# A change to a kernel

A Trainium2 kernel in raw Bass. Each change is traced through the code before it is run; then its result is given, and at the end why.

## The inputs

From the reference program:

~~~python
kernel_name = 'mk_vit_tower_d2_tok_img1024_r4_3e6fa6'
~~~

The reference program's inputs, by name, type and shape:

~~~text
x: float32 [16, 3, 112, 112]
L0_tok_W: float32 [256, 768]
L0_attn_Wq: float32 [256, 256]
L0_attn_Wk: float32 [256, 256]
L0_attn_Wv: float32 [256, 256]
L0_attn_Wb: float32 [256, 4]
L0_attn_conv_q: float32 [4, 256]
L0_attn_conv_k: float32 [4, 256]
L0_attn_conv_v: float32 [4, 256]
L0_attn_g_rms: float32 [64]
L0_attn_Wo: float32 [256, 256]
L0_attn_ln_g: float32 [256]
L0_attn_ln_b: float32 [256]
L0_ffn_wr: float32 [256, 8]
L0_ffn_br: float32 [8]
L0_ffn_w1: float32 [8, 256, 1024]
L0_ffn_b1: float32 [8, 1024]
L0_ffn_w2: float32 [8, 1024, 256]
L0_ffn_b2: float32 [8, 256]
L1_attn_norm_in_w: float32 [256]
L1_attn_conv_w: float32 [256, 1, 4]
L1_attn_conv_b: float32 [256]
L1_attn_q_w: float32 [256, 1024]
L1_attn_k_w: float32 [256, 1024]
L1_attn_v_w: float32 [256, 1024]
L1_attn_out_w: float32 [1024, 256]
L1_attn_alpha_w: float32 [256, 1024]
L1_attn_alpha_b: float32 [1024]
L1_attn_beta_w: float32 [256, 16]
L1_attn_beta_b: float32 [16]
L1_attn_head_norm_w: float32 [16, 64]
L1_attn_u1_w: float32 [256, 64]
L1_attn_u1_b: float32 [64]
L1_attn_u2_w: float32 [64, 256]
L1_attn_u2_b: float32 [256]
L1_attn_ff_norm_w: float32 [256]
L1_attn_ff_w1: float32 [256, 1024]
L1_attn_ff_w3: float32 [256, 1024]
L1_attn_ff_w2: float32 [1024, 256]
L1_ffn_w1: float32 [1024, 256]
L1_ffn_b1: float32 [1024]
L1_ffn_w2: float32 [256, 1024]
L1_ffn_b2: float32 [256]
~~~

## The kernel

This version passes the check below. Parts that the changes do not touch are left out, as marked.

~~~python
import concourse.bass as bass
from concourse import mybir
from contextlib import ExitStack
F32 = mybir.dt.float32
BF16 = mybir.dt.bfloat16
I32 = mybir.dt.int32
E4M3 = mybir.dt.float8e4
E5M10 = mybir.dt.float16
ALU = mybir.AluOpType
ACT = mybir.ActivationFunctionType
AX = mybir.AxisListType
P = 128
B, T, TP = 16, 49, 64
D, KT = 256, 2
BP, HB = B // 2, B // 2
HN = HB * T
# ... lines 17 to 19 left out
TAPS = 4
# ... lines 21 to 28 left out
for _name, _n in (("convq", 8), ("convk", 8), ("convv", 8), ("g_rms", 1), ("ln_g", 2), ("ln_b", 2),
                  ("norm_in", 2), ("conv_w", 8), ("conv_b", 2), ("alpha_b", 8), ("head_norm", 8),
# ... lines 31 to 35 left out
for _name, _n in (("mean", P), ("pick", 62), ("ident", P), ("tie", E), ("eps5", 1), ("eps6", 1), ("eps11", 1),
# ... lines 37 to 45 left out
def tower(nc, patches, tok_w, qkv0_w, wo0, small_w, moe_w1, moe_w2, moe_b1, moe_b2, rows, params, consts, masks,
          qka_w, v_w, out_w, u2_w, ff_w13, ff_w2, ffn_w1, ffn_w2, out):
    ctx = ExitStack()
    with ctx:
        def sb(name, cols, dt=F32):
            return ctx.enter_context(nc.sbuf_tensor(name, [P, cols], dt))
        def sem(name):
            return ctx.enter_context(nc.semaphore(name))
# ... lines 54 to 61 left out
        Y = sb("Y", KT * B * TP)[:, :].rearrange("p (k b t) -> p k b t", k=KT, b=B)
        work = sb("work", 4 * B * TP)
        WK = work[:, :].rearrange("p (s b t) -> p s b t", s=4, b=B)
        XC, SQ = WK[:, 0:2], WK[:, 2:4]
        sd = sb("sd", 2 * HN)[:, :].rearrange("p (n b t) -> p n b t", n=2, b=HB)
# ... lines 67 to 80 left out
        def at(off, n):
            assert off + n <= AR, (off, n)
            return arena[:, off:off + n]
        PS = ctx.enter_context(nc.psum_tensor("PS", [P, 8, 512], F32))
        def bank(i, p=slice(0, P)):
            return PS[p, i, 0:HN].rearrange("p (b t) -> p b t", b=HB)
        def c(name):
            return con[:, CON[name][0]:CON[name][0] + CON[name][1]]
        def mask(name):
            return msk[:, MASK[name][0]:MASK[name][0] + MASK[name][1]]
        def pcol(name, j=0, p=slice(0, P)):
            return par[p, PAR[name][0] + j:PAR[name][0] + j + 1]
        def half(x, n, t0=0):
            if len(x.shape) == 3:
                return x[:, HB * n:HB * n + HB, t0:t0 + T]
            return x[:, :, HB * n:HB * n + HB, t0:t0 + T]
        def over(x, k):
            return x.unsqueeze(1).broadcast_to([x.shape[0], k] + list(x.shape[1:]))
# ... lines 99 to 127 left out
        MW2 = [w[:, 2048:4096].rearrange("p (f n) -> p f n", f=FT) for w in MW]
        MB1 = [at(18592 + 8 * i, 8) for i in range(NW)]
        MB2 = [at(18592 + 8 * NW + D * i, D) for i in range(NW)]
        ZR = at(24608, NT * D)
        AP1 = at(0, H1 * BP * 2 * T).rearrange("p (h b c t) -> p h b c t", h=H1, b=BP, c=2)
        A1, PT1 = AP1[:, :, :, 0], AP1[:, :, :, 1]
        W1 = at(12544, BP * H1 * DH).rearrange("p (b n) -> p b n", b=BP)
        OT1 = at(0, FT * B * T).rearrange("p (k b t) -> p k b t", k=FT, b=B)
        S0 = 12544 + 8192
# ... lines 137 to 142 stand in the diff
        K_SET = [at(S0 + 4 * BT * i, BT).rearrange("p (b t) -> p b t", b=B) for i in range(NSET)]
        KQ_SET = [at(S0 + 4 * BT * i + BT, 2 * BT).rearrange("p (c b t) -> p c b t", c=2, b=B) for i in range(NSET)]
        FIRST_SET = [at(S0 + 4 * BT * i, 3 * BT).rearrange("p (x n) -> p x n", x=3)[:, 0:3:2] for i in range(NSET)]
        DECAY_SET = [at(S0 + 4 * BT * i + 3 * BT, BT).rearrange("p (b t) -> p b t", b=B) for i in range(NSET)]
        VW = work[:, 2 * big:4 * big].rearrange("p (k n) -> p k n", k=KT)
        OW = at(S0 + 8200 + 6272, FT * D).rearrange("p (f n) -> p f n", f=FT)
        GW = [at(S0 + 12800 + i * KT * 3 * P, KT * 3 * P).rearrange("p (k c n) -> p k c n", k=KT, c=3) for i in range(2)]
        FW13 = at(S0, KT * 2 * 1024).rearrange("p (k c n) -> p k c n", k=KT, c=2)
        FW2 = at(S0 + 4096, FT * D).rearrange("p (f n) -> p f n", f=FT)
# ... lines 152 to 160 left out
        loads = {n: sem("loaded_" + n) for n in (
            "patches0", "patches1", "patches2", "patches3", "patches4", "patches5", "consts", "qkv0", "wo0", "v1", "out_w", "ff13", "ff2", "ffn1", "ffn2")}
        w_loaded = [sem(f"expert_loaded{i}") for i in range(NW)]
        g_loaded = [sem(f"heads_loaded{i}") for i in range(2)]
        out_stored = sem("out_stored")
        zeroed = sem("zeroed")
        fill_ready = sem("fill_ready")
        def spin(n, i):
            for _ in range(n):
                nc.tensor.matmul(PS[:, i, 0:2 * P], fill[:, 0:P], fill, start=True, stop=True)
        def table_ahead(func):
            nc.scalar.activation(sd[:, 1, HB - 1, T - 1:T], fill[:, 0:1], func)
        class Norm:
            s = {n: sem("norm_" + n) for n in
# ... lines 175 to 177 left out
            twin_rooted, twin_inverted, twin_spread = [sem("twin_" + x) for x in ("rooted", "inverted", "spread")]
            count, centres = 0, 0
            def __init__(self, src, dst, eps, center=True, twin=False):
                self.twin, self.spread_bank = twin, 5 if twin else 2
# ... lines 182 to 185 left out
            def pe(self, pe, wait, spare, n_spin=16):
                spin(n_spin, spare)
                if self.center:
                    for n in range(2):
                        wait(pe, n)
                        for k in range(KT):
                            m = nc.tensor.matmul(bank(n), c("mean"), half(self.src[:, k], n),
                                                 start=(k == 0), stop=(k == KT - 1))
                        m.then_inc(self.s["mean_summed"], 1)
                if self.center:
                    spin(10, 7)
                for n in range(2):
                    pe.wait_ge(self.s["squared"], self.v + n + 1)
                    for k in range(KT):
                        for q in range(4):
                            b = HB * n + 2 * q
                            m = nc.tensor.matmul(
                                PS[32 * q:32 * q + 32, 2 + n, 0:2 * T].rearrange("p (b t) -> p b t", b=2),
                                c("mean")[:, 0:32], SQ[:, k, b:b + 2, 0:T], start=(k == 0), stop=(k == KT - 1))
                    m.then_inc(self.s["var_summed"], 1)
                spin(4, 7)
                if self.twin:
                    for n in range(2):
                        pe.wait_ge(self.twin_inverted, n + 1)
                        self.spread_out(n, self.twin_quarters[n]).then_inc(self.twin_spread, 1)
# ... lines 211 to 217 stand in the diff
                                         c("ident")[:, 32 * q:32 * q + 1].broadcast_to([P, P]), quarters,
                                         start=True, stop=True)
                return m
            def act(self, act, wait=None):
                for n in range(2):
                    if wait is not None:
                        wait(act, n)
                    if self.center:
                        act.wait_ge(self.s["centred"], self.vc + n + 1)
                    nc.scalar.activation(half(SQ, n), half(XC if self.center else self.src, n),
                                         ACT.Square).then_inc(self.s["squared"], 1)
                for n in range(2):
                    act.wait_ge(self.s["var_summed"], self.v + n + 1)
                    if self.twin:
                        nc.scalar.activation(self.twin_quarters[n],
                                             PS[:, 2 + n, 0:2 * T].rearrange("p (b t) -> p b t", b=2), ACT.Sqrt,
                                             bias=c("eps11"), scale=1.0 + 1e-6).then_inc(self.twin_rooted, 1)
                    nc.scalar.activation(self.quarters[n],
                                         PS[:, 2 + n, 0:2 * T].rearrange("p (b t) -> p b t", b=2), ACT.Sqrt,
                                         bias=c(self.eps)).then_inc(self.s["rooted"], 1)
            def dve_center(self, dve):
                if self.center:
                    for n in range(2):
                        dve.wait_ge(self.s["mean_summed"], self.vc + n + 1)
                        nc.vector.tensor_tensor(half(XC, n), half(self.src, n), over(bank(n), KT),
# ... lines 243 to 247 left out
            def spread(self, dve, n):
                dve.wait_ge(self.s["spread"], self.v + n + 1)
                return bank(self.spread_bank + n)
            def dve(self, dve):
                self.dve_center(dve)
                self.dve_invert(dve)
                for n in range(2):
                    nc.vector.tensor_tensor(half(self.dst, n), half(XC, n), over(self.spread(dve, n), KT),
                                            ALU.mult).then_inc(self.s["done"], 1)
        def conv(dve, dst, src, name, c0, bias, s, base):
            nc.vector.tensor_scalar(dst, src[:, :, 3:52], pcol(name, c0 + 3), bias, ALU.mult,
                                    *(() if bias is None else (ALU.add,))).then_inc(s, 1)
            for i, j in enumerate((2, 1, 0)):
                dve.wait_ge(s, base + i + 1)
                nc.vector.scalar_tensor_tensor(dst, src[:, :, j:j + T], pcol(name, c0 + j), dst,
                                               ALU.mult, ALU.add).then_inc(s, 1)
        class Delta:
            s = {n: sem("delta_" + n) for n in (
# ... lines 266 to 307 left out
            def pe_sums(self, pe, bank_):
                for m_ in range(4):
                    m = nc.tensor.transpose(PS[:, bank_, m_ * P:(m_ + 1) * P],
                                            ss[:, 2 * m_:2 * m_ + 2].rearrange("p b t -> p (b t)"), c("ident"))
                m.then_inc(self.s["sums_turned"], 1)
            def pe_cols(self, pe, bank_):
                self.wait(pe, "lengths", self.n_lengths)
                nc.tensor.transpose(PS[0:self.S, bank_, 0:P], beta_kk[:, 0:self.S], c("ident"))
                nc.tensor.transpose(PS[0:self.S, bank_, P:2 * P], beta_k[:, 0:self.S], c("ident")) \
                    .then_inc(self.s["cols_turned"], 1)
            def pe_rows(self, pe, g):
                if g >= 4:
                    self.wait(pe, "rows_in", g - 3)
                for r in range(4):
                    m = nc.tensor.transpose(PS[0:self.S, g % 4, r * P:(r + 1) * P],
                                            self.Am[:, :, 1 + 4 * g + r], c("ident"))
                m.then_inc(self.s["turned_in"], 1)
            def dve_lengths(self, dve):
# ... lines 326 to 330 left out
                steps += [
                    lambda: nc.vector.scalar_tensor_tensor(q_eps[:, 0:S], r[:, 0], self.eps, r[:, 0],
                                                           ALU.mult, ALU.mult),
                    lambda: nc.vector.reciprocal(inv_k[:, 0:S], r[:, 1]),
                    lambda: nc.vector.tensor_tensor(beta_k[:, 0:S], beta_tok[:, 0:S], inv_k[:, 0:S], ALU.mult),
                    lambda: nc.vector.tensor_tensor(beta_kk[:, 0:S], beta_k[:, 0:S], inv_k[:, 0:S], ALU.mult),
                    lambda: nc.vector.tensor_scalar(inv_k[:, 0:S], inv_k[:, 0:S], c("second"), None, ALU.mult)]
                for i, step in enumerate(steps):
# ... lines 339 to 347 left out
            def dve_solve(self, dve):
# ... lines 349 to 352 left out
                for g in range(self.NGI):
# ... lines 354 to 356 left out
                    nc.vector.tensor_tensor(
                        self.NS[:, t - BL * k:t - BL * k + 4, :, BL * k:BL * k + nj],
                        PS[0:S, g % 4, :].rearrange("p (r c i) -> p r c i", r=4, c=2)[:, :, :, BL * k:BL * k + nj],
                        bt[:, t:t + 4].broadcast_to([S, 4, 2, nj]), ALU.mult).then_inc(self.s["rows_in"], 1)
# ... lines 361 to 365 left out
                for i in range(BL - 1):
# ... lines 367 to 370 left out
                    nc.vector.tensor_tensor(
                        tmp, self.NS4[:, i + 1:BL, :, i:i + 1].broadcast_to([S, n, 4, i + 1]),
                        self.TS4[:, i:i + 1, :, 0:i + 1].broadcast_to([S, n, 4, i + 1]), ALU.mult) \
# ... lines 374 to 384 left out
            def pe_out(self, pe, ahead=None):
                S = self.S
                for g, (t0, t1) in enumerate(GROUPS):
# ... lines 388 to 392 left out
                    for k in range(2):
                        for r in range(t1 - t0):
                            m = nc.tensor.transpose(PS[:, 2 * (g % 2) + k, r * S:(r + 1) * S],
                                                    self.window(t0 + r, k), c("ident")[0:S, 0:S])
                    m.then_inc(self.s["turned_out"], 1)
            def act_roots(self, act, bank_):
                S = self.S
                self.wait(act, "sums_turned", 1)
                for i in range(2):
                    nc.scalar.activation(
                        root[:, i * S:(i + 1) * S].rearrange("p (h n m) -> p n m h", h=self.nh, n=2),
                        PS[:, bank_, :].rearrange("p (m k n h) -> p k n m h", m=4, k=2, n=2)[:, i, :, :, 0:self.nh],
                        ACT.Sqrt, bias=self.root_bias).then_inc(self.s["rooted"], 1)
# ... lines 406 to 409 left out
            def act_out(self, act, g):
# ... lines 411 to 413 left out
                for k, name in enumerate(("first", "second")):
# ... lines 415 to 426 left out
            def pe_apply(self, pe, between=None):
                n = self.nh // 2
                def turn(j):
                    self.wait(pe, "y_done", j + 1)
                    for q_ in range(2):
                        if j >= 2:
                            self.wait(pe, "y_kept", 2 * (j - 2) + q_ + 1)
                        for b in range(4):
                            m = nc.tensor.transpose(PS[:, 2 * (j % 2) + q_, b * P:(b + 1) * P],
                                                    self.W[:, 4 * q_ + b, j * P:(j + 1) * P], c("ident"))
# ... lines 437 to 486 left out
                def project(f):
                    self.wait(pe, "y_kept", 2 * (f + 1))
                    for u in (0, 2, 1, 3):
                        m = nc.tensor.matmul(bank(4 + u), self.OW[:, f, (u // 2) * P:(u // 2 + 1) * P],
                                             half(self.OT[:, f], u % 2), start=(f == 0), stop=(f == n - 1))
# ... lines 492 to 557 left out
            def dve_apply(self, dve):
                for i in range(1, self.nh + 9):
                    h = i - 1
                    if h < self.nh:
# ... lines 562 to 564 left out
                        nc.vector.tensor_tensor(
                            self.ZT[h % 2], PS[:, 2 + h % 2, :].rearrange("p (b v) -> p b v", b=BP),
                            inv_k[:, h * BP:(h + 1) * BP].unsqueeze(2).broadcast_to([P, BP, DH]),
                            ALU.mult).then_inc(self.s["z_kept"], 1)
# ... lines 569 to 574 left out
                    if 0 <= h < self.nh and h % 2:
# ... lines 576 to 581 left out
                        nc.vector.scalar_tensor_tensor(v, v, 1.0 / DH, self.sums(q_eps, g), ALU.mult, ALU.add) \
# ... lines 583 to 586 left out
            def dve_scale(self, dve, j):
# ... lines 588 to 592 left out
                nc.vector.tensor_tensor(y, y, self.sums(y_var, j).unsqueeze(3).broadcast_to([P, BP, 2, DH]),
                                        ALU.mult).then_inc(self.s["y_done"], 1)
        class WideDelta(Delta):
# ... lines 596 to 605 left out
            def block(self, cc, k):
                s_ = 2 * cc + k
                return slice(32 * s_, 32 * s_ + 32), slice(TP * cc, TP * cc + TP), \
                    c("ident")[TP * cc:TP * cc + TP, TP * cc + BL * k:TP * cc + BL * k + BL]
            def pool_clear(self, pool):
                nc.gpsimd.memset(TS0, 0.0).then_inc(self.s["unit"], 1)
            def pe_cols(self, pe, bank_):
                self.wait(pe, "lengths", self.n_lengths)
                for cc in range(2):
                    for k in range(2):
                        o, r, one_block = self.block(cc, k)
                        for i, x in enumerate((beta_kk, beta_k)):
# ... lines 618 to 634 left out
            def dve_solve(self, dve):
                self.wait(dve, "lengths", self.n_lengths + 1)
                nj = BL - 1
                for n, t in enumerate((slice(1, self.HALF), slice(self.HALF, BL))):
# ... lines 639 to 641 left out
                    nc.vector.tensor_tensor(
                        self.NSw[:, t, 0:nj],
                        PS[:, n, a:a + rows_ * BL].rearrange("p (t j) -> p t j", j=BL)[:, :, 0:nj],
                        self.cols[:, 0, t].unsqueeze(2).broadcast_to([P, rows_, nj]), ALU.mult) \
# ... lines 646 to 650 left out
                for i in range(BL - 1):
# ... lines 652 to 655 left out
                    nc.vector.tensor_tensor(
                        tmp, self.NSw[:, i + 1:BL, i:i + 1].broadcast_to([P, n, i + 1]),
                        self.TSw[:, i:i + 1, BL:BL + i + 1].broadcast_to([P, n, i + 1]), ALU.mult) \
# ... lines 659 to 662 left out
            def pe_out(self, pe):
                S = self.S
                for g, (t0, t1) in enumerate(GROUPS):
# ... lines 666 to 668 left out
                    for r in range(t1 - t0):
                        for cc in range(2):
                            for k in range(2):
                                t = t0 + r
                                if BL * k + t < T:
                                    o, q_, _ = self.block(cc, k)
                                    m = nc.tensor.matmul(PS[q_, 2 * (g % 2) + k, r * S:(r + 1) * S],
                                                         self.TSw[o, t, BL * (1 - k):BL * (1 - k) + TP],
                                                         c("ident")[o, o], start=True, stop=True)
                    m.then_inc(self.s["turned_out"], 1)
        tok_mm, tok_kept = sem("tok_mm"), sem("tok_kept")
        ln_a = Norm(H, X, "eps5")
        proj0, proj0_kept = sem("proj0"), sem("proj0_kept")
        beta0_mm, beta0_kept = sem("beta0_mm"), sem("beta0_kept")
        conv0, silu0 = sem("conv0"), sem("silu0")
        qk_sq, qk_sum, qk_done = [sem("qk0_" + x) for x in ("squared", "summed", "kept")]
        v0_turned, v0_kept = sem("v0_turned"), sem("v0_kept")
        pairs0_mm, pairs0_kept = sem("pairs0_mm"), sem("pairs0_kept")
        delta0 = WideDelta(None, H0, A0, PT0, W0, U0, D0, OT0, None, None, c("eps6"), None, 1e-5,
                       lambda j: pcol("g_rms"), WO0)
        wo_kept = sem("wo_kept")
        ln_b = Norm(Y, Y, "eps5")
        aff, res0 = sem("ln_affine"), sem("residual0")
        ln_c = Norm(H, X, "eps5")
        sc_mm, sc_step, ranks_mm, x_turned, x_kept, cleared, scattered = [sem("route_" + x) for x in (
            "scores", "step", "ranks", "turned", "x_kept", "cleared", "scattered")]
        gathered = [sem(f"answers_gathered{i}") for i in range(BP // 2)]
        stored = [sem(f"answers_stored{i}") for i in range(2)]
        xs_loaded = [sem(f"rows_loaded{i}") for i in range(NT)]
        xt_mm, xt_kept, up_mm, gelu, down_mm, y_kept, y_turned, moe_res = [
            sem("moe_" + x) for x in ("rows_turned", "rows_kept", "up", "gelu", "down", "kept",
# ... lines 700 to 705 stand in the diff
            sem("level_" + x) for x in ("mm", "kept", "kept_act", "moving", "keys", "ends")]
        delta1 = Delta(delta0, H1, A1, PT1, W1, U1, D1, OT1, NS1, TS1, 0.0, 1e-6, 1e-6,
                       lambda j: pcol("head_norm", j), OW)
        gate_mm, gate_act = sem("gate_mm"), sem("gate_act")
        ow_kept = sem("ow_kept")
        rms_ff = Norm(X, None, "eps6", center=False)
        rff = sem("rms_ff_out")
        ff_mm, ff_silu, ff_g, ff_down, ff_res = [sem("ff_" + x) for x in ("mm", "silu", "gated", "down", "res")]
        ln_e = Norm(H, X, "eps5")
        wq_kept, bq_step, l_mm, l_quant, l_down, l_kept, fin = [
            sem("ffn_" + x) for x in ("wq", "bq", "mm", "quantized", "down", "kept", "fin")]
# ... lines 717 to 745 left out
        def place_of(part):
            return {gk: i for i, gk in enumerate([gk for gk in order if part(*gk)])}
        kept_by_dve = place_of(lambda g, k: k <= 3)
        kept_by_act = place_of(lambda g, k: k >= 4)
        moving_of = {}
        for _g, _k in order:
            if _k == 0 or 1 <= _k <= 5:
                moving_of[_g, _k + (_k > 0)] = len(moving_of)
        keys_of = place_of(lambda g, k: k >= 2)
        ends_of = place_of(lambda g, k: 2 <= k <= 5)
        def pieces(x, tau):
            if x == 1 and tau < LAG:
# ... lines 758 to 764 stand in the diff
                    piece[_p] = len(piece)
        summed = {}
        for _g, _k in order:
            if _k == 0:
                summed[_g] = len(summed)
        def one(x):
            return x.rearrange("e p n -> (e p) n") if len(x.shape) == 3 else \
                x.rearrange("e p k n -> (e p) k n") if len(x.shape) == 4 else x
        def pick(g):
# ... lines 774 to 777 left out
        def rep_b(x):
            return x.unsqueeze(1).broadcast_to([P, BP, E])
# ... lines 780 to 785 left out
        route = [
            lambda: tt(sc[:, 0], PS[:, 4, 0:BP * E].rearrange("p (b e) -> p b e", b=BP), rep_b(br_rows), ALU.add),
            lambda: nc.vector.tensor_reduce(scm[:, 0], sc[:, 0], AX.X, ALU.max),
            lambda: tt(sc[:, 1], sc[:, 0], scm[:, 0].unsqueeze(2).broadcast_to([P, BP, E]), ALU.is_equal),
            lambda: tt(sc[:, 2], sc[:, 1], rep_b(c("tie")), ALU.mult),
            lambda: nc.vector.tensor_reduce(scm[:, 1], sc[:, 2], AX.X, ALU.max),
            lambda: tt(sc[:, 3], sc[:, 2], scm[:, 1].unsqueeze(2).broadcast_to([P, BP, E]), ALU.is_equal),
            lambda: ts(sc[:, 3], sc[:, 3], c("valid"), None, ALU.mult),
# ... lines 794 to 798 left out
        route += [
            lambda: tt(c7, sc[:, 5, BP - 1].unsqueeze(2).broadcast_to([P, E, 7]),
                       c("sizes").unsqueeze(1).broadcast_to([P, E, 7]), ALU.is_gt),
            lambda: nc.vector.tensor_reduce(n_tiles, c7, AX.X, ALU.add),
            lambda: nc.vector.tensor_tensor_scan(tiles_upto, c("ones")[:, 0:E], n_tiles, 0.0, ALU.mult, ALU.add),
            lambda: tt(base, tiles_upto, n_tiles, ALU.subtract),
            lambda: ts(base, base, float(P), None, ALU.mult),
            lambda: tt(sc[:, 4], sc[:, 4], sc[:, 5], ALU.add),
            lambda: tt(sc[:, 4], sc[:, 4], rep_b(base), ALU.add),
            lambda: tt(sc[:, 4], sc[:, 4], sc[:, 3], ALU.mult),
            lambda: nc.vector.tensor_reduce(scm[:, 5], sc[:, 4], AX.X, ALU.add),
            lambda: ts(scm[:, 5], scm[:, 5], 1.0, c("valid"), ALU.subtract, ALU.mult),
# ... lines 811 to 813 left out
            lambda: tt(c14, c("tiles").unsqueeze(2).broadcast_to([P, NT, E]),
                       tiles_upto.unsqueeze(1).broadcast_to([P, NT, E]), ALU.is_ge),
# ... lines 816 to 825 left out
        def _(sp):
# ... lines 827 to 863 left out
            for g in range(2, FT):
                sp.wait_ge(g_mm, piece[g - 2, 5] + 1)
# ... lines 866 to 874 left out
            for v in range(4):
                k, n = v // 2, v % 2
                sp.wait_ge(fin, v + 1)
                sp.dma_start(out[k * P:(k + 1) * P].rearrange("d b t -> d (b t)")[:, n * HN:(n + 1) * HN],
                             RES[:, k, HB * n:HB * n + HB].rearrange("p b t -> p (b t)")).then_inc(out_stored, 16)
            sp.wait_ge(out_stored, 64)
        @block.gpsimd
        def _(pool):
            nc.gpsimd.memset(ZR, 0.0).then_inc(zeroed, 1)
            for x in (CV, KQ, VF):
                nc.gpsimd.memset(x, 0.0).then_inc(zeroed, 1)
            for x in (X, Y, ss, A0, PT0):
                nc.gpsimd.memset(x, 0.0).then_inc(zeroed, 1)
            pool.wait_ge(proj0, 12)
            pool.wait_ge(cleared, 16)
# ... lines 890 to 895 stand in the diff
                pool.wait_ge(x_kept, b + 1)
                pool.indirect_dma_start(by_expert, bass.IndirectOffsetOnAxis(scatter_row[:, b:b + 1], 0),
                                        XTOK[:, b], None).then_inc(scattered, 16)
            for i in range(2):
                pool.wait_ge(stored[i], 16 * NT // 2)
            for b in range(BP):
                pool.indirect_dma_start(YG[:, b], None, answers,
                                        bass.IndirectOffsetOnAxis(gather_row[:, b:b + 1], 0)) \
                    .then_inc(gathered[b // 2], 16)
            pool.wait_ge(moe_res, BP)
            nc.gpsimd.memset(at(0, H1 * BP * 2 * T), 0.0).then_inc(zeroed, 1)
            def older_keys(g, k):
# ... lines 908 to 916 left out
                if h == 32:
                    nc.gpsimd.tensor_tensor(K[:, :, 0:1], K[:, :, 0:1], ends[:, :, 16:17], ALU.mult).then_inc(lv_keys, 1)
                    return
                n = 2 if h == 16 else 48 // h
                kb, eb = blocks(K, q)[:, :, 0:n], blocks(ends, q)
                older, end = kb[:, :, :, 0], eb[:, :, 0:n, 1, q - 1:q]
                if q == 1:
                    older, end = older[:, :, :, 0], end[:, :, :, 0]
                else:
                    end = end.broadcast_to([P, B, n, q])
                nc.gpsimd.tensor_tensor(older, older, end, ALU.mult).then_inc(lv_keys, 1)
# ... lines 928 to 934 stand in the diff
                        g, k = at_step(x, tau)
                        if 1 <= k <= 5:
                            older_keys(g, k + 1)
                if tau == TURNED:
                    pool.wait_ge(lv_mm, unit[FT - NSET + 1, 6] + 1)
                    delta1.pool_clear(pool)
            delta1.pool_apply(pool)
        @block.scalar
        def _(act):
# ... lines 944 to 946 left out
            for i, u in enumerate((0, 2, 1, 3)):
                act.wait_ge(tok_mm, i + 1)
                nc.scalar.activation(half(H[:, u // 2], u % 2), bank(u), ACT.Copy).then_inc(tok_kept, 1)
            ln_a.act(act)
            act.wait_ge(zeroed, 2)
            for u in range(12):
                act.wait_ge(proj0, u + 1)
                nc.scalar.activation(CV[:, u // 2, HB * (u % 2):HB * (u % 2) + HB, 3:52], bank(4 + u % 4),
# ... lines 955 to 960 left out
            for j in range(6):
                act.wait_ge(conv0, 4 * (j + 1))
                x = dst0[j][:, :, 0:T]
                nc.scalar.activation(x, x, ACT.Silu).then_inc(silu0, 1)
# ... lines 965 to 976 left out
                nc.scalar.activation(XTOK[:, b], PS[:, b % 4, 0:D], ACT.Copy).then_inc(x_kept, 1)
            for j in range(NT):
                act.wait_ge(w_loaded[j % NW], 64 * (j // NW + 1))
                if j >= 2:
                    act.wait_ge(down_mm, j - 1)
                for f in range(FT):
                    if f % 4 == 0:
                        act.wait_ge(up_mm, 2 * j + f // 4 + 1)
                    nc.scalar.activation(G[:, j % 2, f], PS[:, 4 + 2 * (j % 2) + f // 4, (f % 4) * P:(f % 4 + 1) * P],
# ... lines 986 to 994 stand in the diff
                act.wait_ge(v1_mm, u + 1)
                nc.scalar.activation(W1[:, b, n * 512:(n + 1) * 512], PS[:, value_bank(u), :], ACT.Copy).then_inc(v1_kept, 1)
            def keep_piece(g, u):
                cc, n = u // 2, u % 2
                dst = (KQ_SET[g % NSET][:, 1], K_SET[g % NSET], DECAY_SET[g % NSET])[cc]
                src = bank(piece[g, u] % 3)
                if u == 0:
                    if g >= NSET:
                        act.wait_ge(lv_mm, unit[g - NSET, 6] + 1)
                    if g >= 2:
                        act.wait_ge(g_sum, summed[g - 2] + 1)
                act.wait_ge(g_mm, piece[g, u] + 1)
                if cc < 2:
                    nc.scalar.activation(half(dst, n), src, ACT.Copy).then_inc(g_copied, 1)
                    nc.scalar.activation(half(WK[:, 2 * (g % 2) + cc], n), src, ACT.Square).then_inc(g_kept, 1)
                else:
                    nc.scalar.activation(half(dst, n), src, ACT.Sigmoid, bias=pcol("alpha_b", g)).then_inc(g_kept, 1)
            def keep_level(g, k):
# ... lines 1013 to 1015 left out
                dst = AP1[:, 2 * g:2 * g + 2].rearrange("p h b c t -> p h (b c) t")
                for cc in range(2):
                    o = TP * cc
                    if k == 4:
                        for n in range(3):
                            m = nc.scalar.activation(dst[o:o + 9 + 16 * n, :, :, 9 + 16 * n:17 + 16 * n],
                                                     src[o:o + 9 + 16 * n, :, :, 8 * n:8 * n + 8], ACT.Copy)
                    elif k == 6:
                        m = nc.scalar.activation(dst[o:o + 17, :, :, 17:T], src[o:o + 17], ACT.Copy)
                    else:
# ... lines 1026 to 1032 stand in the diff
                    if at_step(x, tau) is not None:
                        g, k = at_step(x, tau)
                        if k >= 5:
                            act.wait_ge(lv_act, kept_by_act[g, k - 1] + 1)
                        if k >= 4:
                            keep_level(g, k)
                    for g, u in pieces(x, tau):
                        keep_piece(g, u)
                if tau == TURNED:
# ... lines 1042 to 1044 left out
                if tau == TURNED + 1:
                    for n in range(2):
                        act.wait_ge(gate_mm, n + 1)
                        nc.scalar.activation(sd[0:DH, n], bank(1 + n, slice(0, DH)), ACT.Silu,
                                             bias=pcol("u1_b", 0, slice(0, DH))).then_inc(gate_act, 1)
                if 0 <= tau - TURNED - 1 < V_TAIL:
                    keep_value(tau - TURNED - 1)
            def keep_gate(u):
                act.wait_ge(gate_mm, 3 + u)
                nc.scalar.activation(half(Y[:, u // 2], u % 2), bank(4 + u), ACT.Sigmoid,
                                     bias=pcol("u2_b", u // 2)).then_inc(gate_act, 1)
# ... lines 1056 to 1072 left out
            for f in range(FT):
                for n in range(2):
# ... lines 1075 to 1077 left out
                    nc.scalar.activation(G1[:, f % 3, n * HN:(n + 1) * HN], PS[:, 4 + 2 * n, 0:HN], ACT.Silu) \
# ... lines 1079 to 1081 left out
            for f in range(FT):
# ... lines 1083 to 1085 left out
                nc.scalar.activation(HQ[:, f % 4].rearrange("p (n x) -> p n x", n=2),
                                     PS[:, 4 + 2 * (f % 2):6 + 2 * (f % 2), 0:HN], ACT.Relu,
                                     bias=pcol("ffn_b1", f), saturate=False).then_inc(l_quant, 1)
            act.wait_ge(bq_step, 2)
            for v in range(4):
                k, n = v // 2, v % 2
                act.wait_ge(l_down, FT + v)
                nc.scalar.activation(YQ[:, k, HB * n:HB * n + HB], bank(v), ACT.Identity,
                                     bias=pcol("ffn_b2", k)).then_inc(l_kept, 1)
        @block.tensor
        def _(pe):
            pe.wait_ge(fill_ready, 2)
            spin(16, 7)
# ... lines 1099 to 1108 left out
            for u in range(12):
# ... lines 1110 to 1113 left out
                for k in range(KT):
                    m = nc.tensor.matmul(bank(4 + u % 4), QW[:, k, j * P:(j + 1) * P], half(X[:, k], n),
# ... lines 1116 to 1126 left out
            for g in range(2):
                for cc in range(2):
                    for n in range(2):
                        m = nc.tensor.matmul(bank(4, lengths_rows(cc, n)), pick(g), half(WK[:, 2 * cc + g], n),
# ... lines 1131 to 1134 left out
            for b in range(BP):
                if b >= 4:
                    pe.wait_ge(v0_kept, b - 3)
                for k in range(KT):
                    m = nc.tensor.transpose(PS[:, b % 4, k * P:(k + 1) * P],
                                            VF[:, k, 2 * b:2 * b + 2].rearrange("p b t -> p (b t)"), c("ident"))
# ... lines 1141 to 1174 left out
            for b in range(BP):
                if b >= 4:
                    pe.wait_ge(x_kept, b - 3)
                for k in range(KT):
                    m = nc.tensor.transpose(PS[:, b % 4, k * P:(k + 1) * P],
                                            X[:, k, 2 * b:2 * b + 2].rearrange("p b t -> p (b t)"), c("ident"))
                m.then_inc(x_turned, 1)
            pe.wait_ge(sc_step, 7)
            for i, name in enumerate(("upto_rows", "ones")):
# ... lines 1184 to 1187 left out
            def turn(j):
# ... lines 1189 to 1191 left out
                for k in range(KT):
                    m = nc.tensor.transpose(PS[:, j % 2, k * P:(k + 1) * P], XS[:, j, k * P:(k + 1) * P], c("ident"))
# ... lines 1194 to 1214 left out
            spin(60, 7)
# ... lines 1216 to 1221 left out
                if j:
                    down(j - 1)
            down(NT - 1)
            for b in range(BP):
                if b % 2 == 0:
                    pe.wait_ge(gathered[b // 2], 32)
                if b >= 4:
                    pe.wait_ge(moe_res, b - 3)
                for k in range(KT):
# ... lines 1231 to 1238 stand in the diff
                if i >= 3:
                    pe.wait_ge(g_kept, i - 2)
                for k in range(KT):
                    m = nc.tensor.matmul(bank(i % 3), GW[g % 2][:, k, u // 2], half(Y[:, k], u % 2),
                                         start=(k == 0), stop=(k == KT - 1))
                m.then_inc(g_mm, 1)
            def lengths(g):
                pe.wait_ge(g_kept, piece[g, 3] + 1)
                for cc in range(2):
                    for n in range(2):
                        m = nc.tensor.matmul(bank(3, lengths_rows(cc, n)), pick(g), half(WK[:, 2 * (g % 2) + cc], n),
                                             start=(summed[g] == 0), stop=(summed[g] == FT - 1))
                m.then_inc(g_sum, 1)
            def small(g, k):
                K, moving = K_SET[g % NSET], KQ_SET[g % NSET]
                pb = 4 + 2 * (g % 2)
                if k == 0:
                    pe.wait_ge(g_kept, piece[g, 3] + 1)
# ... lines 1257 to 1267 left out
                for pair in range(BP):
                    for hd in range(2):
                        r = slice(DH * hd, DH * hd + DH)
                        for b in (2 * pair, 2 * pair + 1):
                            o = PS[TP * (b % 2):TP * (b % 2) + T, pb + hd]
                            if k == 0:
                                v, o = moving[r, 1, b], o[:, pair * T:(pair + 1) * T]
                            else:
                                v = later(moving[r, :, b], LEVELS[k - 1])
                                o = o[:, pair * 64:pair * 64 + 64].rearrange("p (c s) -> p c s", c=2)
# ... lines 1278 to 1284 stand in the diff
                if u >= V_TAIL + 4:
                    pe.wait_ge(v1_kept, u - 3)
                for k in range(KT):
                    m = nc.tensor.matmul(PS[:, value_bank(u), :], Y[:, k, 2 * b:2 * b + 2].rearrange("p b t -> p (b t)"),
                                         VW[:, k, n * 512:(n + 1) * 512], start=(k == 0), stop=(k == KT - 1))
                m.then_inc(v1_mm, 1)
            for tau in range(N_STEPS):
                for x in range(2):
                    if at_step(x, tau) is not None:
# ... lines 1294 to 1299 left out
                    if tau >= 7 * (FT // 2 - 1) + LAG:
                        pe.wait_ge(g_kept, len(piece))
                if tau == TURNED - 1:
                    for b in range(BP):
                        for k in range(KT):
                            m = nc.tensor.matmul(PS[:, 0, b * H1:(b + 1) * H1],
                                                 Y[:, k, 2 * b:2 * b + 2].rearrange("p b t -> p (b t)"), wb1[:, k],
                                                 start=(k == 0), stop=(k == KT - 1))
                    m.then_inc(b1_mm, 1)
                if tau == TURNED:
                    pe.wait_ge(Norm.s["done"], ln_d.vc + 2)
                    for n in range(2):
                        for k in range(KT):
                            m = nc.tensor.matmul(bank(1 + n, slice(0, DH)), u1[:, k], half(X[:, k], n),
# ... lines 1314 to 1336 left out
            def gate(u):
                nc.tensor.matmul(bank(4 + u), u2[0:DH, (u // 2) * P:(u // 2 + 1) * P], sd[0:DH, u % 2],
# ... lines 1339 to 1360 left out
            def ff_up(f):
                for n in range(2):
                    if f:
                        pe.wait_ge(ff_g, 2 * (f - 1) + n + 1)
                    for cc in range(2):
                        for k in range(KT):
                            m = nc.tensor.matmul(bank(4 + 2 * n + cc), FW13[:, k, cc, f * P:(f + 1) * P],
                                                 half(SQ[:, k], n), start=(k == 0), stop=(k == KT - 1))
# ... lines 1369 to 1387 left out
            def l_up(f):
                if f >= 2:
                    pe.wait_ge(l_quant, f - 1)
                for n in range(2):
                    for k in range(KT):
                        m = nc.tensor.matmul(bank(4 + 2 * (f % 2) + n), LW1[:, k, f * P:(f + 1) * P],
                                             half(X[:, k], n), start=(k == 0), stop=(k == KT - 1))
# ... lines 1395 to 1409 left out
        def _(dve):
# ... lines 1411 to 1417 left out
            for j in range(6):
                dve.wait_ge(proj0_kept, 2 * (j + 1))
                conv(dve, dst0[j][:, :, 0:T], CV[:, j], taps[j // 2], TAPS * (j % 2), None, conv0, 4 * j)
            dve.wait_ge(qk_sum, 1)
            nc.vector.tensor_copy(ss[:, 0:HB, 0:T], bank(4)).then_inc(qk_done, 1)
# ... lines 1423 to 1425 left out
            for u in range(4):
# ... lines 1427 to 1429 left out
                for cc, (dst, name) in enumerate(((A0, "strict"), (PT0, "upto"))):
                    m = mask(name).unsqueeze(1).unsqueeze(1).broadcast_to([P, 2, 4, T])
# ... lines 1432 to 1437 left out
            for i, u in enumerate((0, 2, 1, 3)):
                delta0.wait(dve, "proj_mm", i + 1)
                nc.vector.tensor_tensor(half(Y[:, u // 2], u % 2), bank(4 + u), half(X[:, u // 2], u % 2), ALU.add) \
                    .then_inc(wo_kept, 1)
            ln_b.dve(dve)
            for n in range(2):
                for k in range(KT):
                    y = half(Y[:, k], n)
                    dve.wait_ge(Norm.s["done"], ln_b.vc + n + 1)
                    nc.vector.tensor_scalar(y, y, pcol("ln_g", k), pcol("ln_b", k), ALU.mult, ALU.add).then_inc(aff, 1)
                dve.wait_ge(aff, 2 * (n + 1))
                nc.vector.tensor_tensor(half(H, n), half(H, n), half(Y, n), ALU.add).then_inc(res0, 1)
            ln_c.dve(dve)
            dve.wait_ge(sc_mm, 1)
            for i, step in enumerate(route):
# ... lines 1453 to 1466 left out
            for b in range(BP):
                dve.wait_ge(y_turned, b + 1)
                h = H[:, :, 2 * b:2 * b + 2, 0:T]
                nc.vector.tensor_tensor(
                    h, h, PS[:, 4 + b % 4, 0:D].rearrange("p (k c t) -> p k c t", k=KT, c=2)[:, :, :, 0:T],
                    ALU.add).then_inc(moe_res, 1)
            nc.vector.memset(XP1[:, :, :, 0:3], 0.0).then_inc(cvw, 1)
            ln_d.dve_center(dve)
            for n in range(2):
# ... lines 1476 to 1489 stand in the diff
            dve.wait_ge(zeroed, 10)
            def keep_diagonal(g):
                pb = 4 + 2 * (g % 2)
                dve.wait_ge(lv_mm, unit[g, 0] + 1)
                src = PS[:, pb:pb + 2, 0:HN].rearrange("p h (b t) -> p h b t", b=BP)
                mk = mask("diag").unsqueeze(1).unsqueeze(1).broadcast_to([P, 2, BP, T])
                nc.vector.copy_predicated(PT1[:, 2 * g:2 * g + 2], mk, src).then_inc(lv_kept, 1)
            def keep_level(g, k):
                pb, h = 4 + 2 * (g % 2), LEVELS[k - 1]
# ... lines 1499 to 1504 left out
            def first_moving(g):
                dve.wait_ge(g_kept, piece[g, 5] + 1)
                nc.vector.tensor_tensor(KQ_SET[g % NSET].rearrange("p c b t -> p c (b t)"), FIRST_SET[g % NSET],
                                        over(DECAY_SET[g % NSET].rearrange("p b t -> p (b t)"), 2), ALU.mult) \
                    .then_inc(lv_moving, 1)
            def later_moving(g, k):
# ... lines 1511 to 1516 left out
                if h == 32:
                    v = moving[:, :, :, 33:T]
                    nc.vector.tensor_tensor(v, v, over(ends[:, :, 32:33].broadcast_to([P, B, 16]), 2),
                                            ALU.mult).then_inc(lv_moving, 1)
                elif h == 2:
                    v = moving[:, :, :, 2:T:2]
                    nc.vector.tensor_tensor(v, v, over(ends[:, :, 1:T:2], 2), ALU.mult).then_inc(lv_moving, 1)
                else:
                    end = blocks(ends, q)[:, :, :, 0, q - 1:q].broadcast_to([P, B, 48 // h, q])
                    for cc in range(2):
                        v = blocks(moving[:, cc], q)[:, :, :, 1]
                        m = nc.vector.tensor_tensor(v, v, end, ALU.mult)
                    m.then_inc(lv_moving, 1)
            for tau in range(N_STEPS):
# ... lines 1531 to 1541 left out
                if tau == TURNED - 1:
                    dve.wait_ge(g_sum, FT)
                    nc.vector.tensor_copy(ss[:, 0:HB, 0:T], bank(3)).then_inc(ss_kept, 1)
                if tau == TURNED:
                    dve.wait_ge(b1_mm, 1)
                    nc.vector.tensor_tensor(beta_tok[:, :].rearrange("p (h b) -> p h b", h=H1),
                                            PS[:, 0, 0:P].rearrange("p (b h) -> p h b", h=H1),
                                            bb_rows.unsqueeze(2).broadcast_to([P, H1, BP]), ALU.add).then_inc(b1_added, 1)
# ... lines 1550 to 1556 left out
            for i, u in enumerate((0, 2, 1, 3)):
                k, n = u // 2, u % 2
                delta1.wait(dve, "proj_mm", i + 1)
                nc.vector.tensor_tensor(half(Y[:, k], n), half(Y[:, k], n), bank(4 + u), ALU.mult).then_inc(ow_kept, 1)
                dve.wait_ge(ow_kept, 2 * i + 1)
                nc.vector.tensor_tensor(half(X[:, k], n), half(X[:, k], n), half(Y[:, k], n), ALU.add) \
                    .then_inc(ow_kept, 1)
            rms_ff.dve_invert(dve)
            for n in range(2):
                scale = rms_ff.spread(dve, n)
                for k in range(KT):
                    nc.vector.scalar_tensor_tensor(half(SQ[:, k], n), half(X[:, k], n), pcol("ff_norm", k),
                                                   scale, ALU.mult, ALU.mult).then_inc(rff, 1)
            for f in range(FT):
                for n in range(2):
                    dve.wait_ge(ff_silu, 2 * f + n + 1)
                    g_ = G1[:, f % 3, n * HN:(n + 1) * HN]
                    nc.vector.tensor_tensor(g_, g_, PS[:, 5 + 2 * n, 0:HN], ALU.mult).then_inc(ff_g, 1)
                if f == 1:
                    for n in range(2):
                        dve.wait_ge(ow_kept, 4 * (n + 1))
                        nc.vector.tensor_tensor(half(H, n), half(H, n), half(X, n), ALU.add).then_inc(ff_res, 1)
# ... lines 1579 to 1585 left out
            for n in range(2):
                dve.wait_ge(ff_down, FT + n)
                dve.wait_ge(ff_res, n + 1)
                nc.vector.tensor_tensor(half(H, n), half(H, n),
                                        PS[:, 2 * n:2 * n + 2, 0:HN].rearrange("p k (b t) -> p k b t", b=HB), ALU.add) \
                    .then_inc(ff_res, 1)
            ln_e.dve(dve)
            for v in range(4):
                k, n = v // 2, v % 2
                b = slice(HB * n, HB * n + HB)
                dve.wait_ge(l_kept, v + 1)
                nc.vector.tensor_tensor(RES[:, k, b], half(H[:, k], n), YQ[:, k, b], ALU.add).then_inc(fin, 1)
# ... lines 1598 to 1603 left out
def _constants(np):
# ... lines 1605 to 1610 left out
    put("ident", np.eye(P))
# ... lines 1612 to 1625 left out
    def mput(name, f, toks):
        for i in range(T):
            for s, t in enumerate(toks):
# ... lines 1629 to 1636 left out
def kernel(**inputs):
# ... lines 1638 to 1644 left out
    conv = lambda w: w.T.reshape(KT, P, TAPS).transpose(1, 0, 2).reshape(P, KT * TAPS)
    params = np.concatenate([
        conv(a["L0_attn_conv_q"]), conv(a["L0_attn_conv_k"]), conv(a["L0_attn_conv_v"]),
        np.concatenate([a["L0_attn_g_rms"]] * 2)[:, None], _cols(np, a["L0_attn_ln_g"]),
        _cols(np, a["L0_attn_ln_b"]), _cols(np, a["L1_attn_norm_in_w"]),
        conv(a["L1_attn_conv_w"].reshape(D, TAPS).T), _cols(np, a["L1_attn_conv_b"]),
# ... lines 1651 to 1661 left out
    arrays = {
# ... lines 1663 to 1668 left out
        "moe_b2": np.broadcast_to(a["L0_ffn_b2"][:, None], (E, P, D)),
# ... lines 1670 to 1686 left out
~~~

## The check

Each version is built for the chip and then run in the instruction-level simulator with its race detector on. The run must end, and the outputs must be finite and agree with the reference within bounds. A version can fail by a data race, a semaphore race, a deadlock, NaN or inf, wrong values, a read of memory that it has not written, or a refusal by the build. The simulator fills memory that was never written with NaN and refuses most reads of bytes that still belong to an earlier tile.

## Change 1, to the kernel above

~~~diff
--- before.py
+++ after.py
@@ -137,6 +137,7 @@
         NS1, TS1 = at(S0, BL * 4 * BL), at(S0 + 2500, BL * ROW)
         U1 = at(S0 + 8200, H1 * BP * T).rearrange("p (h b t) -> p h b t", h=H1, b=BP)
         D1 = at(S0, H1 * BP * DH).rearrange("p (h b v) -> p h b v", h=H1, b=BP)
+        TAP1 = at(32868, TAPS * P).rearrange("p (j n) -> p j n", j=TAPS)
         XP1 = at(S0, KT * B * 52).rearrange("p (k b t) -> p k b t", k=KT, b=B)
         big = B * TP
         NSET, BT = 4, B * T
@@ -211,7 +212,8 @@
                 for n in range(2):
                     pe.wait_ge(self.s["inverted"], self.v + n + 1)
                     self.spread_out(self.spread_bank + n, self.quarters[n]).then_inc(self.s["spread"], 1)
-                spin(6, 7)
+                if not self.twin:
+                    spin(6, 7)
             def spread_out(self, i, quarters):
                 for q in range(4):
                     m = nc.tensor.matmul(PS[:, i, 2 * T * q:2 * T * (q + 1)].rearrange("p (b t) -> p b t", b=2),
@@ -700,6 +702,7 @@
                                       "turned", "res")]
         ln_d = Norm(H, X, "eps5", twin=True)
         cvw, conv1, silu1 = sem("conv1_in"), sem("conv1"), sem("silu1")
+        taps_ready, conv1_mm = sem("taps_ready"), sem("conv1_mm")
         b1_mm, b1_added, b1_kept, v1_mm, v1_kept = sem("beta1_mm"), sem("beta1_added"), sem("beta1_kept"), sem("v1_mm"), sem("v1_kept")
         g_mm, g_copied, g_kept, g_sum, ss_kept = [sem("g_" + x) for x in ("mm", "copied", "kept", "summed", "sums_kept")]
         lv_mm, lv_kept, lv_act, lv_moving, lv_keys, lv_ends = [
@@ -758,7 +761,8 @@
                 return [(1, 2 * tau), (1, 2 * tau + 1)]
             gk = at_step(x, tau)
             return [(gk[0] + 2, gk[1] - 1)] if gk is not None and gk[1] and gk[0] + 2 < FT else []
-        piece = {(0, _u): _u for _u in range(6)}
+        FIRST = (0, 2, 4, 1, 3, 5)
+        piece = {(0, _u): _i for _i, _u in enumerate(FIRST)}
         for _tau in range(N_STEPS):
             for _x in range(2):
                 for _p in pieces(_x, _tau):
@@ -890,6 +894,9 @@
             pool.wait_ge(qk_sum, 1)
             delta0.pool_clear(pool)
             delta0.pool_apply(pool)
+            for j in range(TAPS):
+                nc.gpsimd.tensor_tensor(TAP1[:, j], c("ident"), pcol("conv_w", TAPS + j).broadcast_to([P, P]),
+                                        ALU.mult).then_inc(taps_ready, 1)
             pool.wait_ge(sc_step, N_ROUTE)
             pool.wait_ge(cleared, 16)
             for b in range(BP):
@@ -928,7 +935,7 @@
                 pool.wait_ge(lv_keys, keys_of[g, k] + 1)
                 e0, e1 = eb[:, :, :, 0, q - 1], eb[:, :, :, 1, q - 1]
                 nc.gpsimd.tensor_tensor(e1, e1, e0, ALU.mult).then_inc(lv_ends, 1)
-            pool.wait_ge(silu1, 2)
+            pool.wait_ge(silu1, 4)
             for tau in range(N_STEPS):
                 for x in range(2):
                     if at_step(x, tau) is not None:
@@ -986,9 +993,11 @@
                                          ACT.Gelu, bias=MB1[j % NW][:, f:f + 1]).then_inc(gelu, 1)
             table_ahead(ACT.Sqrt)
             ln_d.act(act)
-            for k in range(KT):
-                act.wait_ge(conv1, 4 * (k + 1))
-                nc.scalar.activation(Y[:, k, :, 0:T], Y[:, k, :, 0:T], ACT.Silu).then_inc(silu1, 1)
+            for n in range(2):
+                act.wait_ge(conv1_mm, n + 1)
+                nc.scalar.activation(half(Y[:, 1], n), bank(4 + 3 * n), ACT.Silu, bias=pcol("conv_b", 1)).then_inc(silu1, 1)
+                act.wait_ge(conv1, TAPS * (n + 1))
+                nc.scalar.activation(half(Y[:, 0], n), half(Y[:, 0], n), ACT.Silu).then_inc(silu1, 1)
             act.wait_ge(Norm.s["done"], ln_d.vc + 2)
             def keep_value(u):
                 b, n = u // 2, u % 2
@@ -1026,7 +1035,7 @@
                         nc.scalar.activation(dst[o:o + 1, :, :, 1:17], src[o:o + 1, :, :, 0:16], ACT.Copy)
                         m = nc.scalar.activation(dst[o:o + 33, :, :, 33:T], src[o:o + 33, :, :, 16:32], ACT.Copy)
                 m.then_inc(lv_act, 1)
-            for u in range(6):
+            for u in FIRST:
                 keep_piece(0, u)
             for tau in range(N_STEPS):
                 for x in range(2):
@@ -1231,8 +1240,14 @@
                     m = nc.tensor.transpose(PS[:, 4 + b % 4, k * P:(k + 1) * P], YG[:, b, k * P:(k + 1) * P], c("ident"))
                 m.then_inc(y_turned, 1)
             ln_d.pe(pe, wait_half(moe_res, BP // 2, BP), 0, 0)
-            spin(40, 7)
-            pe.wait_ge(silu1, 2)
+            pe.wait_ge(taps_ready, TAPS)
+            for n in range(2):
+                pe.wait_ge(cvw, (2, 4)[n])
+                for j in range(TAPS):
+                    m = nc.tensor.matmul(bank(4 + 3 * n), TAP1[:, j], XP1[:, 1, HB * n:HB * n + HB, j:j + T],
+                                         start=(j == 0), stop=(j == TAPS - 1))
+                m.then_inc(conv1_mm, 1)
+            pe.wait_ge(cvw, 5)
             def project(g, u):
                 i = piece[g, u]
                 pe.wait_ge(g_loaded[g % 2], 16 * (g // 2 + 1))
@@ -1278,7 +1293,8 @@
                                 o = o[:, :, 0:slots_of(LEVELS[k - 1])].rearrange("p c (n i) -> p c n i", n=v.shape[2])
                             m = nc.tensor.matmul(o, K[r, b, :], v, start=True, stop=True)
                 m.then_inc(lv_mm, 1)
-            for u in range(6):
+            for u in FIRST:
+                pe.wait_ge(silu1, 2 + 2 * (u % 2))
                 project(0, u)
             def value(u):
                 b, n = u // 2, u % 2
@@ -1476,14 +1492,19 @@
                 dve.wait_ge(Norm.twin_rooted, n + 1)
                 nc.vector.reciprocal(ln_d.twin_quarters[n], ln_d.twin_quarters[n]).then_inc(Norm.twin_inverted, 1)
             ln_d.dve_invert(dve)
-            for n in range(2):
+            def conv1_in(n, k):
                 dve.wait_ge(Norm.twin_spread, n + 1)
-                for k in range(KT):
-                    nc.vector.scalar_tensor_tensor(XP1[:, k, HB * n:HB * n + HB, 3:52], half(XC[:, k], n),
-                                                   pcol("norm_in", k), bank(n), ALU.mult, ALU.mult).then_inc(cvw, 1)
-            dve.wait_ge(cvw, 5)
-            for k in range(KT):
-                conv(dve, Y[:, k, :, 0:T], XP1[:, k], "conv_w", TAPS * k, pcol("conv_b", k), conv1, 4 * k)
+                nc.vector.scalar_tensor_tensor(XP1[:, k, HB * n:HB * n + HB, 3:52], half(XC[:, k], n),
+                                               pcol("norm_in", k), bank(n), ALU.mult, ALU.mult).then_inc(cvw, 1)
+            def conv1_first(n):
+                dve.wait_ge(cvw, 3 + 2 * n)
+                conv(dve, half(Y[:, 0], n), XP1[:, 0, HB * n:HB * n + HB], "conv_w", 0, pcol("conv_b", 0), conv1, TAPS * n)
+            conv1_in(0, 1)
+            conv1_in(0, 0)
+            conv1_in(1, 1)
+            conv1_first(0)
+            conv1_in(1, 0)
+            conv1_first(1)
             for n in range(2):
                 nc.vector.tensor_tensor(half(X, n), half(XC, n), over(ln_d.spread(dve, n), KT),
                                         ALU.mult).then_inc(Norm.s["done"], 1)
~~~

### Trace

1. Hunks in order.
- `TAP1 = at(32868, TAPS * P)`: 512 new arena columns.
- `spin(6, 7)` at the end of `Norm.pe` is skipped for the twin norm.
- New semaphores `taps_ready` and `conv1_mm`.
- `FIRST = (0, 2, 4, 1, 3, 5)` reorders `piece` for g=0.
- Pool: four `tensor_tensor` writes of `TAP1`, before the wait for `sc_step`.
- Pool: the `silu1` wait goes from 2 to 4.
- ACT: Silu by halves, k=1 from banks 4 and 7, k=0 in place in `Y`.
- ACT: `keep_piece(0, u)` in FIRST order.
- PE: `spin(40, 7)` and the `silu1` wait give way to waits on `taps_ready` and `cvw` and eight matmuls.
- PE: projections in FIRST order with `silu1` waits.
- DVE: `XP1` filled in a new order; the vector convolution only for k=0, by halves.

2. The arithmetic. `TAP1[:, j]` is `ident` times column `conv_w[4+j]`, a diagonal matrix. As lhsT it gives out[p] = w[p, 4+j] * rhs[p]. The rhs is `XP1[:, 1, 8n:8n+8, j:j+T]`. The old `conv` used `src[:, :, j:j+T]` with `pcol(name, c0 + j)`, c0 = 4 for k=1, and 3:52 for j=3. Taps agree for j = 0..3. ACT adds `pcol("conv_b", 1)` before Silu, as the old bias for k=1. The output is 8*49 = 392 fp32 values, under 512. `start` is set at j=0 and `stop` at j=3. Values agree apart from summation order.

3. Operand legality. GpSimd reads `c("ident")` and a [P,1] column broadcast by step 0, both in SBUF, and writes SBUF; no PSUM operand. ACT reads banks 4 and 7 and writes SBUF. Legal.

4. Can DVE or PE read `XP1` too early? The padding memset brings `cvw` to 1. Then `conv1_in(0,1)` gives 2, `(0,0)` 3, `(1,1)` 4, `(1,0)` 5. PE for n=0 waits for 2: padding and k=1 first half. PE for n=1 waits for 4: k=1 second half. `conv1_first(0)` waits for 3 and `conv1_first(1)` for 5. The Trainium skill's PSUM page says the VectorE queue is strict FIFO, so each count identifies its writers. All increments are DVE's. Each read is covered.

5. Counts of `conv1`. With base 0, waits are 1, 2, 3 and the final value is 4; with base 4 they are 5, 6, 7 and the final value is 8. ACT waits 4 and then 8. `conv1_mm` reaches 1 and 2, on the last matmul of each group; the TensorE page says matmuls complete in program order. ACT adds to `silu1`: after n=0 it is 2, after n=1 it is 4.

6. `Y` reads by PE. `project(0,u)` uses `half(Y[:, k], u % 2)`. For u=0,2,4 the wait is 2, both k of half 0. For u=1,3,5 the wait is 4. While half 1 is written, PE reads half 0, different bytes. Pool waits for 4. Later projections and values follow these waits on PE's queue.

7. PSUM banks. The twin norm uses 0,1 for means and twin spreads, 2,3 for variance, 5,6 for the main spread. Bank 4 + 3*n is 4 and 7. DVE's earlier `moe_res` reads of 4..7 end before DVE raises `cvw` to 2. Does a spin overwrite bank 7 after its convolution? The spins of `Norm.pe` come earlier on PE, and `spin(40, 7)` is gone. The next printed writes are projections to banks 0, 1, 2. PE waits `cvw` 5 first, so DVE has finished with twin banks 0 and 1. ACT's variance read of bank 2 precedes its Silus, and `silu1` 2 guards the first projection. `small(0,0)` writes 4 and 5 only after `g_kept` 5, which ACT raises after the Silus and after waiting for `done`, DVE's reads of 5 and 6. No bank meets two engines.

8. Piece order. `piece` becomes 0:0, 2:1, 4:2, 1:3, 3:4, 5:5. ACT and PE both iterate FIRST, and bank i%3 agrees. For u=1, i=3, PE waits `g_kept` 1, the release of bank 0; for u=5, i=5, it waits 3. `lengths(0)` waits piece[0,3]+1 = 5, which covers u = 0,2,4,1,3, hence all four squares and copies. `first_moving` waits 6, all six. SP's g=2 load waits `g_mm` 6, all projections. The order of `g_copied` changes to u=0,2,1,3, still four counts.

9. Overwriting `XP1`. It occupies 20736..22400 and overlaps set 0. ACT's first `keep_piece` write comes after waits for `conv1` 8, `conv1_mm` 2 and `done`; by then both DVE and PE have finished reading. Closed.

10. `TAP1` spans 32868..33380. `GW[0]` starts at 20736+12800 = 33536: clear. `OW` ends at 37256, so the bound assert holds. `DECAY_SET[3]` spans 32496..33280 and overlaps, but ACT writes it in `keep_piece(3, 4)` after a `g_mm` count that follows the tap matmuls on PE. `U1` from 28936 overlaps and belongs to the still later delta stage. `ZR` starts at 24608; its NT and the layer 0 and expert buffers near 32868 lie in left-out lines. The printed `MB1` and `MB2` start at 18592, well below. No printed buffer is live there between the Pool write and the PE read.

11. Is `TAP1` complete for PE? `pe.wait_ge(taps_ready, TAPS)` needs 4, one per Pool instruction, each raised on completion of all cores. Nothing else raises it.

12. Old readers of `Y` against the new ACT write of k=1. The last printed reader is DVE's `res0` addition, before DVE's `cvw` increments; PE waits on those, and ACT on PE. Ordered through the chain.

13. Cycle check. Pool builds the taps before waiting for the route, so PE gets them. DVE's fills need `twin_spread`, which PE issued inside `ln_d.pe`; the final `X` product needs the main spread, also issued there. ACT needs DVE and PE, neither of which waits on ACT before giving its counts. PE's `g_kept` 1 at i=3 needs `done`, which DVE raises without PE's projections. No cycle.

14. Weighing. The riskiest new access is the tap block at 32868, guarded on its read side by `taps_ready` 4 and on later reuse by `g_mm`; earlier tenants are not printed. All counts, banks and taps agree, so a pass is expected, with the hidden arena layout as the remaining doubt.

Verdict before the run: it passes the check (chance of passing: 82 in 100).

### Result

The version passed the check. It also gave the right result on a Trainium2 chip.

## Why change 1 passed

A near version failed with a data race:

~~~text
PsumBankConflict: PSUM bank conflict (core 0): PE WRITE(PS) and the earlier DVE READ(PS) both use PSUM bank 1, partitions 0-31, and nothing orders them: the earlier instruction is DVE instruction #228 and engine PE is only synchronized with DVE instructions through #227.
[cut]
~~~

From that version to this one:

~~~diff
--- before.py
+++ after.py
@@ -1248,4 +1248,5 @@
                                          start=(j == 0), stop=(j == TAPS - 1))
                 m.then_inc(conv1_mm, 1)
+            pe.wait_ge(cvw, 5)
             def project(g, u):
                 i = piece[g, u]
~~~

The tightest place is PSUM bank 1. It holds the second twin spread, which `conv1_in(1, 0)` reads as `bank(n)`. On DVE that read now comes after `conv1_first(0)`. PE's projections reuse banks 0 to 2, and the second one, u=2 with `piece` 1, writes bank 1.

Its guard is `pe.wait_ge(silu1, 2 + 2 * (u % 2))`, which is 2 for even u. ACT reaches 2 after waiting for `conv1` 4, the last increment of `conv1_first(0)`. The tap matmuls wait for `cvw` 4 at most, the count of `conv1_in(1, 1)`. Neither wait covers `conv1_in(1, 0)`, which raises `cvw` to 5. The added `pe.wait_ge(cvw, 5)` stands before every projection and closes that gap.

The near version lacks only that line. Its message names a PE write and DVE read #228 on bank 1, with PE synchronized through #227. Likely #228 is `conv1_in(1, 0)`, #227 the last tap of `conv1_first(0)`, and the write `project(0, 2)`. The rule that two engines' accesses to one bank and quadrant must be ordered comes from the message and from the Trainium skill's PSUM page.

The trace in hindsight. The forecast was right. Step 7 decided it: "PE waits `cvw` 5 first, so DVE has finished with twin banks 0 and 1". It did not show that `silu1` 2 alone would miss the read.

Step 13 is false in "neither of which waits on ACT before giving its counts": DVE waits for `Norm.twin_rooted` and PE for `squared`, both raised in `ln_d.act`, which precedes the Silus, so there is still no cycle. Step 10 is false in "`MB1` and `MB2` start at 18592": `MB2` starts at 18592 + 8 * NW.

Step 10 also rested on left-out arena tenants. The result settles that doubt for this program, and the chip run gave right values.

To carry over. When a change delays one DVE read of a PSUM bank past work that releases a consumer, check that PE's wait before reusing the bank covers that very read, not only the instruction ahead of it.
